# A change to a kernel

A Trainium2 kernel in Tile for eight cores. Each change is traced through the code before it is run; then its result is given, and at the end why.

## The inputs

From the reference program:

~~~python
kernel_name = 'mk_decoder_postln_d1_seqx_r8_54f964'
~~~

The reference program's inputs, by name, type and shape, before any split over the cores:

~~~text
x: bfloat16 [8, 128, 512]
ctx_4096: bfloat16 [8, 128, 512]
L0_attn_w_qkv: bfloat16 [512, 6144]
L0_attn_w_o: bfloat16 [4096, 512]
L0_xattn_Wq: bfloat16 [512, 4096]
L0_xattn_Wk: bfloat16 [512, 1024]
L0_xattn_Wv: bfloat16 [512, 1024]
L0_xattn_Wo: bfloat16 [4096, 512]
L0_xattn_q_norm_w: bfloat16 [128]
L0_xattn_k_norm_w: bfloat16 [128]
L0_ffn_w1q: bfloat16 [1376, 128]
L0_ffn_a1: bfloat16 [2, 512]
L0_ffn_b1: bfloat16 [1376, 2]
L0_ffn_w3q: bfloat16 [1376, 128]
L0_ffn_a3: bfloat16 [2, 512]
L0_ffn_b3: bfloat16 [1376, 2]
L0_ffn_w2q: bfloat16 [512, 344]
L0_ffn_a2: bfloat16 [2, 1376]
L0_ffn_b2: bfloat16 [512, 2]
~~~

## The kernel

This version passes the check below. Parts that the changes do not touch are left out, as marked.

~~~python
import numpy as np
import concourse.bass as bass
from concourse import mybir
from concourse.replica_groups import get_hbm_peer
A = mybir.ActivationFunctionType
ALU = mybir.AluOpType
AX = mybir.AxisListType
BF = mybir.dt.bfloat16
F32 = mybir.dt.float32
ALL = [list(range(8))]
NH, NKV, D, S, H = 32, 8, 128, 128, 512
FR = (128, 128, 88)
CH = 344
HT = 64
SELF = [(0, 0), (0, 1), (1, 0), (0, 2), (0, 3), (1, 1), (1, 2), (1, 3)]
CROSS = [(0, 0), (0, 1), (0, 2), (0, 3), (1, 0), (1, 1), (1, 2), (1, 3)]
LAT = {"PE": 0.2, "ACT": 0.19, "DVE": 0.16, "POOL": 0.13, "DMA": 1.25, "NET": 0.35}
NEAR, CLP, CLT = 0.12, 1.5, 0.3
class Plan:
    def __init__(self, cap, start):
        self.ops, self.cap, self.start = [], cap, start
        self.last, self.readers = {}, {}
    def op(self, engs, fn, r=(), w=(), a=(), lat=None, bias=0.0):
        if isinstance(engs, tuple):
            engs = [engs]
        i = len(self.ops)
        deps = set()
        for k in r:
            if k not in self.last:
                raise KeyError(k)
            deps.update(self.last[k])
        for k in w:
            deps.update(self.last.get(k, ()))
            deps.update(self.readers.get(k, ()))
        for k in r:
            self.readers.setdefault(k, []).append(i)
        for k in w:
            self.last[k] = [i]
            self.readers[k] = []
        deps.discard(i)
        self.ops.append(dict(engs=engs, fn=fn, deps=deps, a=list(a), touch=set(r) | set(w), lat=lat, bias=bias))
    def safe(self, i):
        done = list(self.done)
        held = dict(self.held)
        uses = dict(self.nuse)
        def run(j):
            done[j] = True
            for pool, key in self.ops[j]["a"]:
                held[pool] += 1
            for k in self.ops[j]["touch"]:
                if k in self.where:
                    uses[k] -= 1
                    if not uses[k]:
                        held[self.where[k]] -= 1
        def fits(j):
            o = self.ops[j]
            if not all(done[d] for d in o["deps"]):
                return False
            need = {}
            for pool, _ in o["a"]:
                need[pool] = need.get(pool, 0) + 1
            return all(held[p] + c <= self.cap[p] for p, c in need.items())
        run(i)
        left = [j for j in self.left if j != i]
        while any(held.values()):
            for x, j in enumerate(left):
                if fits(j):
                    run(j)
                    left.pop(x)
                    break
            else:
                return False
        return True
    def run(self):
        n = len(self.ops)
        self.where, self.nuse = {}, {}
        for o in self.ops:
            for pool, key in o["a"]:
                self.where[key] = pool
        for o in self.ops:
            for k in o["touch"]:
# ... lines 82 to 101 left out
        while left:
            cand = []
            for i in left:
# ... lines 105 to 111 left out
                for pool, c in need.items():
# ... lines 113 to 116 left out
                    ta = max(ta, sl[c - 1])
                if not ok:
                    continue
                best = None
                for e, d in o["engs"]:
                    t = max(ta, free[e])
                    for q in o["deps"]:
                        same = eng[q] == e
                        t = max(t, fin[q] + (0.03 if same else (self.ops[q]["lat"] or LAT[eng[q]])))
                    if best is None or t + d < best[1]:
                        best = (t, t + d, e)
                cand.append((best[0], best[1], best[2], i))
            while True:
                if not cand:
                    raise RuntimeError("no operation can start: " + str([(j, self.ops[j]["fn"].__name__, self.ops[j]["a"], [(d, self.ops[d]["fn"].__name__) for d in self.ops[j]["deps"] if not self.done[d]]) for j in left[:12]]) + str({p: (self.held[p], slots[p]) for p in self.cap if self.held[p]}) + str([k for k in self.slot if self.nuse[k]]))
# ... lines 132 to 141 left out
            o = self.ops[i]
            for pool, key in o["a"]:
                s = min((x, y) for y, x in enumerate(slots[pool]) if x is not None)[1]
                slots[pool][s] = None
                self.slot[key] = s
                self.held[pool] += 1
            fin[i], eng[i], self.done[i] = f, e, True
            free[e] = f
            left.remove(i)
# ... lines 151 to 161 left out
def input_shard_spec():
    m = (("core_a", "core_b"), None, None)
    return {
        "x": m,
        "ctx_4096": m,
        "L0_attn_w_o": ("hbm", None),
        "L0_xattn_Wq": (None, "hbm"),
        "L0_xattn_Wk": (None, "hbm"),
        "L0_xattn_Wv": (None, "hbm"),
        "L0_xattn_Wo": ("hbm", None),
    }
def kernel(tc, ins, outs):
    nc = tc.nc
    V, SC, G, PE, SP = nc.vector, nc.scalar, nc.gpsimd, nc.tensor, nc.sync
    pos = np.arange(S)
    rel = pos[:, None] - pos[None, :]
    dist = np.where(rel >= 0, np.sqrt(np.maximum(rel, 0)), 1e30).astype(np.float32)
    dist2 = np.stack([dist, dist / 16.0]).astype(np.float32)
    slopes = [float(2.0 ** (-(h + 1) / 4.0)) for h in range(16)]
    dist_d = nc.inline_tensor(dist2, name="dist_tab")
    ident_d = nc.inline_tensor(np.eye(128, dtype=np.float32), name="ident_tab")
    with (
        tc.sbuf_pool(name="const", bufs=1) as cp,
        tc.sbuf_pool(name="w", bufs=1) as wp,
        tc.sbuf_pool(name="act", bufs=1) as ap,
        tc.sbuf_pool(name="rot", bufs=2) as rp,
        tc.sbuf_pool(name="small", bufs=4) as sp,
        tc.psum_pool(name="pps", bufs=1) as pps,
        tc.psum_pool(name="pacc", bufs=1) as pacc,
    ):
        rcv = [ap.tile([128, 512], BF, name=f"rcv{i}") for i in range(2)]
        rch = [ap.tile([HT, 512], BF, name=f"rch{i}") for i in range(2)]
        rco = [ap.tile([HT, 512], F32, name=f"rco{i}") for i in range(2)]
        every = [[ap.tile([HT, 8, 256], BF, name=f"every{i}{c}") for c in range(2)] for i in range(2)]
        shared = [t[:] for t in rcv + rch + rco + every[0] + every[1]]
        with tc.collective(replica_groups=ALL, shared_outs=shared, sems=8) as cc:
            body(tc, ins, outs, cc, rcv, rch, rco, every, cp, wp, ap, rp, sp, pps, pacc,
                 dist_d, ident_d, slopes)
def body(tc, ins, outs, cc, rcv, rch, rco, every, cp, wp, ap, rp, sp, pps, pacc,
         dist_d, ident_d, slopes):
    nc = tc.nc
    V, SC, G, PE, SP = nc.vector, nc.scalar, nc.gpsimd, nc.tensor, nc.sync
    SC.preload_act_table_set("natural_log_exp_and_others")
    par = SP.partition_id() % 2
    xb = [ap.tile([128, 512], BF, name=f"xb{b}") for b in range(2)]
    cb = [ap.tile([128, 512], BF, name=f"cb{b}") for b in range(2)]
    SC.dma_start(out=xb[0][:], in_=ins["x"][0])
    ident_f = cp.tile([128, 128], F32, name="ident_f")
    SC.dma_start(out=ident_f[:], in_=ident_d[:])
    dist_s = cp.tile([128, 128], F32, name="dist_s")
    wqkv = ins["L0_attn_w_qkv"].rearrange("(k p) c -> p k c", p=128)
    wod = ins["L0_attn_w_o"].rearrange("(h p) c -> p h c", p=128)
    swkv = [wp.tile([128, 4, 2, 256], BF, name=f"swkv{i}") for i in range(2)]
    swq, swo, xwq, xwo = ([None] * 4 for _ in range(4))
    wk = wp.tile([128, 4, 512], BF, name="wk")
    wv = wp.tile([128, 4, 512], BF, name="wv")
    nw = sp.tile([128, 2], BF, name="nw", bufs=1)
    wqd = ins["L0_xattn_Wq"].rearrange("(k p) c -> p k c", p=128)
    wo2d = ins["L0_xattn_Wo"].rearrange("(h p) c -> p h c", p=128)
    def load_skv(i, j):
        SP.dma_start(out=swkv[i][:, :, j, :], in_=wqkv[:, :, bass.ds(par * 512 + (4096 + 1024 * j + 256 * i), 256)])
    def load_w(dst, g, key, src):
        dst[g] = wp.tile([128, 4, 512], BF, name=f"wt{P.slot[key]}")
        SP.dma_start(out=dst[g][:], in_=src)
    def load_dist():
        SP.dma_start(out=dist_s[:], in_=dist_d.rearrange("t p f -> p t f")[:, bass.ds(par, 1), :])
    def load_nw():
        SP.dma_start(out=nw[:, 0:1], in_=ins["L0_xattn_q_norm_w"].rearrange("(p o) -> p o", o=1))
        SP.dma_start(out=nw[:, 1:2], in_=ins["L0_xattn_k_norm_w"].rearrange("(p o) -> p o", o=1))
    fw = {n: wp.tile([128, 4, 3, 128], BF, name=f"fw{n}") for n in ("1", "3")}
    fbx = wp.tile([128, 2, 1376], BF, name="fbx")
    fw2 = wp.tile([128, 4, CH], BF, name="fw2")
    b2T = wp.tile([2, 512], BF, name="b2T")
    a13 = wp.tile([4, 512], BF, name="a13")
    a2 = wp.tile([2, 1376], BF, name="a2")
    G.memset(fbx[:], 0.0)
    def load_ffn(e):
        V.tensor_scalar(out=fw["1"][:, 0:1, 0, 0:1].rearrange("p a b -> p (a b)"), in0=rcv[0][:, 0:1], scalar1=0.0,
                        scalar2=None, op0=ALU.mult)
        for i, n in enumerate(("1", "3")):
            src = ins[f"L0_ffn_w{n}q"].rearrange("(c h) k -> h c k", c=4)
            for j in range(3):
                SP.dma_start(out=fw[n][0 : FR[j], :, j, :], in_=src[j * 128 : j * 128 + FR[j]])
        SP.dma_start(out=fw2[:], in_=ins["L0_ffn_w2q"].rearrange("(c p) k -> p c k", p=128))
        SP.dma_start(out=a13[0:2, :], in_=ins["L0_ffn_a1"][:, :])
        SP.dma_start(out=a13[2:4, :], in_=ins["L0_ffn_a3"][:, :])
        SP.dma_start(out=a2[:], in_=ins["L0_ffn_a2"][:, :])
        with nc.allow_non_contiguous_dma(reason="transposed low-rank factor"):
            for i, n in enumerate(("1", "3")):
                SP.dma_start(out=fbx[2 * i : 2 * i + 2, i, :], in_=ins[f"L0_ffn_b{n}"].rearrange("h r -> r h"))
            SP.dma_start(out=b2T[:], in_=ins["L0_ffn_b2"].rearrange("d r -> r d"))
    ident = cp.tile([128, 128], BF, name="ident")
    ones = cp.tile([128, 1], BF, name="ones")
    mhalf = cp.tile([128, 4], F32, name="mhalf")
    epst = {v: cp.tile([128, 1], F32, name=f"eps{i}") for i, v in enumerate((1e-5, 128e-6))}
    zt = cp.tile([128, 512], BF, name="zt")
    t13s = [ap.tile([128, HT], BF, name=f"t13{b}") for b in range(2)]
    V.memset(zt[:], 0.0)
    V.tensor_copy(out=ident[:], in_=ident_f[:])
# ... lines 261 to 266 left out
    def mk(names, shape, dt=BF):
        return [ap.tile(shape, dt, name=f"{names}{b}") for b in range(2)]
# ... lines 269 to 272 left out
    wqk = sp.tile([128, 1], F32, name="wqk", bufs=1)
    fwT = {n: ap.tile([128, 3, 4, 128], BF, name=f"fwT{n}") for n in ("1", "3")}
    w2T = ap.tile([128, 3, 512], BF, name="w2T")
    a13T = ap.tile([128, 4, 4], BF, name="a13T")
    a2T = ap.tile([128, 4, 3, 2], BF, name="a2T")
    SCL = float(D ** -0.5)
    UNITS = SELF + CROSS
# ... lines 280 to 285 left out
    P = Plan(cap, dict(PE=3.1, ACT=1.0, DVE=0.6, POOL=1.5, DMA=1.4, NET=0.0))
    T = {}
    def psum(key, shape, dt=F32):
        T[key] = pps.tile(shape, dt, name=f"ps{P.slot[key]}")
        return T[key]
    def buf(name, key, shape, dt=BF):
        pool = sp if name in ("nm", "sm", "r", "bs", "rq", "rst", "kss", "rk", "st", "mv", "lnr") else (
            rp if name in rot else ap)
        T[key] = pool.tile(shape, dt, name=f"{name}_{P.slot[key]}", bufs=1)
        return T[key]
    def copy(e, out, in_, scale=None):
        if e == "ACT":
            SC.activation(out=out, in_=in_, func=A.Copy, scale=1.0 if scale is None else scale)
        elif scale is None:
            V.tensor_copy(out=out, in_=in_)
        else:
            V.tensor_scalar(out=out, in0=in_, scalar1=scale, scalar2=None, op0=ALU.mult)
    def flat(t):
        return t.rearrange("p a b -> p (a b)")
# ... lines 305 to 307 left out
    def ld(key, dur, dst, src):
        P.op(("DMA", dur), lambda e: SP.dma_start(out=dst, in_=src), r=["lead"], w=[key])
# ... lines 310 to 315 left out
    for g in range(4):
        for key, dst, src in (
            (f"wq{g}", swq, wqkv[:, :, bass.ds(par * 2048 + 512 * g, 512)]),
            (f"wo{g}", swo, wod[:, 4 * g : 4 * g + 4, :]),
            (f"xwq{g}", xwq, wqd[:, :, 512 * g : 512 * g + 512]),
            (f"xwo{g}", xwo, wo2d[:, 4 * g : 4 * g + 4, :]),
        ):
            P.op(("DMA", 1.59), lambda e, g=g, dst=dst, key=key, src=src: load_w(dst, g, key, src), r=["lead"], w=[key],
                 a=[("wt", key)])
    P.op(("DMA", 0.2), lambda e: load_dist(), r=["lead"], w=["dist"])
    P.op(("DMA", 0.12), lambda e: load_nw(), r=["lead"], w=["nw"])
    ld("xb1", 0.4, xb[1][:], ins["x"][1])
    for b in range(2):
# ... lines 329 to 331 left out
    def transpose(src, dst, sk, dk, n=128, engs=EV16):
        pk = "p" + dk
        def pe(e):
            ps = psum(pk, [128, 4, n], BF)
            for k in range(4):
                PE.transpose(ps[:, k, :], src()[:, k * 128 : k * 128 + 128], ident[0:n, 0:n])
        P.op(("PE", 0.27), pe, r=[sk, "ident"], w=[pk], a=[("ps", pk)])
        P.op(engs, lambda e: copy(e, dst()[:], flat(T[pk][:])), r=[pk], w=[dk])
    def kv(b, i, split=False):
        w, key, pk = swkv[i], f"kv{b}{i}", f"pkv{b}{i}"
        def pe_k(e):
            ps = psum(pk, [128, 512])
            for j in range(2):
                for k in range(4):
                    PE.matmul(ps[:, j * 128 : j * 128 + 128], w[:, k, 0, j * 128 : j * 128 + 128],
                              xT[b][:, k * 128 : k * 128 + 128], start=k == 0, stop=k == 3)
        def pe_v(e):
            ps = psum(pk + "v", [128, 256]) if split else T[pk][:, 256:512]
            for k in range(4):
                PE.matmul(ps[:] if split else ps, xT[b][:, k * 128 : k * 128 + 128], w[:, k, 1, :],
                          start=k == 0, stop=k == 3)
        P.op(("PE", 0.53), pe_k, r=[f"xT{b}", f"wk{i}", "warm"], w=[pk], a=[("ps", pk)])
        if split:
            def ev_k(e):
                buf("skv", key, [128, 512])
                copy(e, T[key][:, 0:256], T[pk][:, 0:256])
            P.op([("DVE", 0.34)], ev_k, r=[pk], w=[key], a=[("skv", key)])
            P.op(("PE", 0.53), pe_v, r=[f"xT{b}", f"wv{i}"], w=[pk + "v"], a=[("ps", pk + "v")])
            P.op([("DVE", 0.34), ("ACT", 0.3)], lambda e: copy(e, T[key][:, 256:512], T[pk + "v"][:]), r=[pk + "v", key],
                 w=[key + "v"])
        else:
            P.op(("PE", 0.53), pe_v, r=[f"xT{b}", f"wv{i}"], w=[pk])
            def ev(e):
                buf("skv", key, [128, 512])
                copy(e, T[key][:], T[pk][:])
            P.op([("DVE", 0.6), ("ACT", 0.48)], ev, r=[pk], w=[key, key + "v"], a=[("skv", key)])
    def qproj(t):
        b, g = UNITS[t]
        cross = t >= 8
        src = x1T[b] if cross else xT[b]
        pk, key = f"pq{t}", f"qT{t}"
        def pe(hs):
            def f(e):
                w = xwq[g] if cross else swq[g]
                if 0 in hs:
                    psum(pk, [128, 512])
                for h in hs:
                    for k in range(4):
                        PE.matmul(T[pk][:, h * 128 : h * 128 + 128], w[:, k, h * 128 : h * 128 + 128],
                                  src[:, k * 128 : k * 128 + 128], start=k == 0, stop=k == 3)
            return f
        rr = [f"x1T{b}", f"xwq{g}"] if cross else [f"xT{b}", f"wq{g}"]
        P.op(("PE", 0.53), pe((0, 1)), r=rr, w=[pk], a=[("ps", pk)])
        P.op(("PE", 0.53), pe((2, 3)), r=rr, w=[pk])
        def ev(e):
            buf("qT", key, [128, 512])
            copy(e, T[key][:], T[pk][:], None if cross else SCL)
        P.op(EV32, ev, r=[pk], w=[key], a=[("qT", key)])
        if cross:
            def sq(e):
                buf("qsq", f"qsq{t}", [128, 512])
                (G if e == "POOL" else V).tensor_tensor(out=T[f"qsq{t}"][:], in0=T[key][:], in1=T[key][:], op=ALU.mult)
            def ss(e):
                psum(f"pss{t}", [128, 4])
                for h in range(4):
                    PE.matmul(T[f"pss{t}"][:, h : h + 1], T[f"qsq{t}"][:, h * 128 : h * 128 + 128], ones[:],
                              start=True, stop=True)
            P.op([("DVE", 0.335), ("POOL", 1.1)], sq, r=[key], w=[f"qsq{t}"], a=[("qsq", f"qsq{t}")])
            P.op(("PE", 0.1), ss, r=[f"qsq{t}"], w=[f"pss{t}"], a=[("ps", f"pss{t}")])
            rsqrt("rq", f"rq{t}", f"pss{t}", lambda: T[f"pss{t}"][:], 4, 128e-6)
    def rsqrt(name, key, src, ap_, n, eps, p=128, pool=False):
        rk = "t" + key
        def add(e):
            buf("rst", rk, [128, 4], F32)
            V.tensor_scalar(out=T[rk][0:p, 0:n], in0=ap_(), scalar1=eps, scalar2=None, op0=ALU.add)
        def pw(e):
            buf(name, key, [128, n], F32)
            G.tensor_tensor(out=T[key][0:p], in0=T[rk][0:p, 0:n], in1=mhalf[0:p, 0:n], op=ALU.pow)
        def ln(e):
            buf("rst", rk, [128, 4], F32)
            SC.activation(out=T[rk][0:p, 0:n], in_=ap_(), func=A.Ln, bias=epst[eps][0:p])
        def ex(e):
            buf(name, key, [128, n], F32)
            SC.activation(out=T[key][0:p], in_=T[rk][0:p, 0:n], func=A.Exp, scale=-0.5)
        if pool:
            P.op(("DVE", 0.07), add, r=[src], w=[rk], a=[("rst", rk)])
            P.op(("POOL", 0.52), pw, r=[rk], w=[key], a=[(name, key)])
        else:
            P.op(("ACT", 0.19), ln, r=[src], w=[rk], a=[("rst", rk)])
            P.op(("ACT", 0.1), ex, r=[rk], w=[key], a=[(name, key)])
    def scale_rows(e, out, in_, r, hs, n):
        if e == "POOL":
            a, z = hs[0], hs[-1] + 1
            G.tensor_tensor(out=out[:, a:z, :], in0=in_[:, a:z, :],
                            in1=r[:, a:z].unsqueeze(2).broadcast_to([128, z - a, n]), op=ALU.mult)
        else:
            for h in hs:
                V.tensor_scalar(out=out[:, h, :], in0=in_[:, h, :], scalar1=r[:, h : h + 1], scalar2=None, op0=ALU.mult)
    def self_unit(t):
        b, g = UNITS[t]
        qk, kk, i = f"qT{t}", f"kv{b}{g // 2}", g % 2
        sk = f"ps{t}"
        def pe_s(e):
            psum(sk, [128, 512])
            for h in range(4):
                PE.matmul(T[sk][:, h * 128 : h * 128 + 128], T[qk][:, h * 128 : h * 128 + 128],
                          T[kk][:, i * 128 : i * 128 + 128], start=True, stop=True)
        P.op(("PE", 0.27), pe_s, r=[qk, kk], w=[sk], a=[("ps", sk)])
        def biased(e):
            buf("sb", f"sb{t}", [128, 4, 128], F32)
            for h in range(4):
                V.scalar_tensor_tensor(out=T[f"sb{t}"][:, h, :], in0=dist_s[:], scalar=-slopes[4 * g + h],
                                       in1=T[sk][:, h * 128 : h * 128 + 128], op0=ALU.mult, op1=ALU.add)
        def mx(e):
            buf("nm", f"nm{t}", [128, 4], F32)
            V.tensor_reduce(out=T[f"nm{t}"][:], in_=T[f"sb{t}"][:], axis=AX.X, op=ALU.max, negate=True)
        P.op(("DVE", 0.81), biased, r=[sk, "dist"], w=[f"sb{t}"], a=[("sb", f"sb{t}")])
        P.op(("DVE", 0.6), mx, r=[f"sb{t}"], w=[f"nm{t}"], a=[("nm", f"nm{t}")])
        def ex(j):
            def f(e):
                if j == 0:
                    buf("P", f"P{t}", [128, 4, 128])
                    buf("sm", f"sm{t}", [128, 4], F32)
                for h in (2 * j, 2 * j + 1):
                    SC.activation(out=T[f"P{t}"][:, h, :], in_=T[f"sb{t}"][:, h, :], func=A.Exp,
                                  bias=T[f"nm{t}"][:, h : h + 1], accum_out=T[f"sm{t}"][:, h : h + 1])
            return f
        P.op(("ACT", 0.78), ex(0), r=[f"sb{t}", f"nm{t}"], w=[f"P{t}", f"sm{t}"], a=[("P", f"P{t}"), ("sm", f"sm{t}")])
        P.op(("ACT", 0.78), ex(1), r=[f"sb{t}", f"nm{t}"], w=[f"P{t}", f"sm{t}"])
        def rc(e):
            buf("r", f"r{t}", [128, 4], F32)
            buf("Pn", f"Pn{t}", [128, 4, 128])
            V.reciprocal(out=T[f"r{t}"][:], in_=T[f"sm{t}"][:])
        def sc_d(e):
            scale_rows(e, T[f"Pn{t}"], T[f"P{t}"], T[f"r{t}"], (2, 3), 128)
        def sc_p(e):
            scale_rows(e, T[f"Pn{t}"], T[f"P{t}"], T[f"r{t}"], (0, 1), 128)
        P.op(("DVE", 0.1), rc, r=[f"sm{t}"], w=[f"r{t}", f"Pn{t}"],
             a=[("r", f"r{t}"), ("Pn", f"Pn{t}")])
        P.op([("DVE", 0.34), ("POOL", 0.57)], sc_d, r=[f"P{t}", f"r{t}", f"Pn{t}"], w=[f"Pn{t}_d"])
        P.op([("DVE", 0.34), ("POOL", 0.57)], sc_p, r=[f"P{t}", f"r{t}", f"Pn{t}"], w=[f"Pn{t}_p"])
        def pe_t(e):
            psum(f"pt{t}", [128, 512], BF)
            for h in range(4):
                PE.transpose(T[f"pt{t}"][:, h * 128 : h * 128 + 128], T[f"Pn{t}"][:, h, :], ident[:])
        P.op(("PE", 0.27), pe_t, r=[f"Pn{t}", f"Pn{t}_d", f"Pn{t}_p"], w=[f"pt{t}"], a=[("ps", f"pt{t}")])
        def ev_t(e):
            buf("PT", f"PT{t}", [128, 512])
            copy(e, T[f"PT{t}"][:], T[f"pt{t}"][:])
        P.op(EV16, ev_t, r=[f"pt{t}"], w=[f"PT{t}"], a=[("PT", f"PT{t}")])
        def pe_pv(e):
            psum(f"pv{t}", [128, 512])
            PE.matmul(T[f"pv{t}"][:], T[kk][:, 256 + i * 128 : 384 + i * 128], T[f"PT{t}"][:], start=True, stop=True)
        P.op(("PE", 0.27), pe_pv, r=[f"PT{t}", kk, kk + "v"], w=[f"pv{t}"], a=[("ps", f"pv{t}")])
        out_unit(t)
    def out_unit(t):
        b, g = UNITS[t]
        wkey = f"wo{g}" if t < 8 else f"xwo{g}"
        ak = f"acc{t // 8}{b}"
        def ev(e):
            buf("oT", f"oT{t}", [128, 512])
            copy(e, T[f"oT{t}"][:], T[f"pv{t}"][:])
        P.op(EV32, ev, r=[f"pv{t}"], w=[f"oT{t}"], a=[("oT", f"oT{t}")])
        def pe(hs):
            def f(e):
                w = swo[g] if t < 8 else xwo[g]
                if g == 0 and 0 in hs:
                    T[ak] = pacc.tile([128, 512], F32, name=f"acc{P.slot[ak]}")
                for h in hs:
                    PE.matmul(T[ak][:], T[f"oT{t}"][:, h * 128 : h * 128 + 128], w[:, h, :],
                              start=g == 0 and h == 0, stop=g == 3 and h == 3)
            return f
        P.op(("PE", 0.53), pe((0, 1)), r=[f"oT{t}", wkey], w=[ak], a=[("acc", ak)] if g == 0 else [])
        P.op(("PE", 0.53), pe((2, 3)), r=[f"oT{t}", wkey], w=[ak])
    def cross_unit(t):
        b, g = UNITS[t]
        qk = f"qT{t}"
        for i in range(2):
            sk, a, z = f"ps{t}_{i}", 2 * i, 2 * i + 2
            def pe_s(e, i=i, sk=sk):
                psum(sk, [128, 2, 256])
                for j in range(2):
                    h = 2 * i + j
                    PE.matmul(T[sk][:, j, :], T[qk][:, h * 128 : h * 128 + 128], kTx[b][:, g, :], start=True, stop=True)
            P.op(("PE", 0.27), pe_s, r=[qk, f"kTx{b}0", f"kTx{b}1"], w=[sk], a=[("ps", sk)])
            def mx(e, i=i, sk=sk):
                buf("nm", f"nm{t}_{i}", [128, 2], F32)
                V.tensor_reduce(out=T[f"nm{t}_{i}"][:], in_=T[sk][:], axis=AX.X, op=ALU.max, negate=True)
            P.op(("DVE", 0.6), mx, r=[sk], w=[f"nm{t}_{i}"], a=[("nm", f"nm{t}_{i}")])
            def bs(e, i=i, a=a, z=z):
                buf("bs", f"bs{t}_{i}", [128, 2], F32)
                V.tensor_tensor(out=T[f"bs{t}_{i}"][:], in0=T[f"nm{t}_{i}"][:], in1=T[f"rq{t}"][:, a:z], op=ALU.mult)
            P.op(("DVE", 0.08), bs, r=[f"nm{t}_{i}", f"rq{t}"], w=[f"bs{t}_{i}"], a=[("bs", f"bs{t}_{i}")])
            def ex(e, i=i, a=a, sk=sk):
                buf("P", f"P{t}_{i}", [128, 2, 256])
                buf("sm", f"sm{t}_{i}", [128, 2], F32)
                for j in range(2):
                    SC.activation(out=T[f"P{t}_{i}"][:, j, :], in_=T[sk][:, j, :], func=A.Exp,
                                  bias=T[f"bs{t}_{i}"][:, j : j + 1], scale=T[f"rq{t}"][:, a + j : a + j + 1],
                                  accum_out=T[f"sm{t}_{i}"][:, j : j + 1])
            P.op(("ACT", 1.09), ex, r=[sk, f"bs{t}_{i}", f"rq{t}"], w=[f"P{t}_{i}", f"sm{t}_{i}", f"ex{t}_{i}"],
                 a=[("P", f"P{t}_{i}"), ("sm", f"sm{t}_{i}")])
            def rc(e, i=i):
                buf("r", f"r{t}_{i}", [128, 2], F32)
                V.reciprocal(out=T[f"r{t}_{i}"][:], in_=T[f"sm{t}_{i}"][:])
            P.op(("DVE", 0.09), rc, r=[f"sm{t}_{i}"], w=[f"r{t}_{i}"], a=[("r", f"r{t}_{i}")])
            def sc(e, i=i):
                buf("Pn", f"Pn{t}_{i}", [128, 2, 256])
                scale_rows(e, T[f"Pn{t}_{i}"], T[f"P{t}_{i}"], T[f"r{t}_{i}"], (0, 1), 256)
            P.op([("POOL", 1.0), ("DVE", 0.4)], sc, r=[f"P{t}_{i}", f"r{t}_{i}"], w=[f"Pn{t}_{i}"],
                 a=[("Pn", f"Pn{t}_{i}")])
        def pe_t(e):
            psum(f"pt{t}", [128, 2, 2, 2, 128], BF)
            for i in range(2):
                for kb in range(2):
                    for j in range(2):
                        PE.transpose(T[f"pt{t}"][:, i, kb, j, :], T[f"Pn{t}_{i}"][:, j, kb * 128 : kb * 128 + 128], ident[:])
        P.op(("PE", 0.53), pe_t, r=[f"Pn{t}_0", f"Pn{t}_1"], w=[f"pt{t}"], a=[("ps", f"pt{t}")])
        for i in range(2):
            def ev_t(e, i=i):
                buf("PT", f"PT{t}_{i}", [128, 2, 256])
                copy(e, flat(T[f"PT{t}_{i}"][:]), T[f"pt{t}"][:, i].rearrange("p a b c -> p (a b c)"))
            P.op(EV16, ev_t, r=[f"pt{t}"], w=[f"PT{t}_{i}"], a=[("PT", f"PT{t}_{i}")])
        def pe_pv(e):
            psum(f"pv{t}", [128, 512])
            for i in range(2):
                for kb in range(2):
                    PE.matmul(T[f"pv{t}"][:, i * 256 : i * 256 + 256], vx[b][:, kb, g * 128 : g * 128 + 128],
                              T[f"PT{t}_{i}"][:, kb, :], start=kb == 0, stop=kb == 1)
        P.op(("PE", 0.53), pe_pv, r=[f"PT{t}_0", f"PT{t}_1", f"vx{b}0", f"vx{b}1"], w=[f"pv{t}"], a=[("ps", f"pv{t}")])
        out_unit(t)
    def peers(sends):
        for arm in tc.SwitchCoreId([mybir.EngineType.Pool], n=128):
            p = get_hbm_peer(arm.pa)
            sends(arm.logical % 2, p.peer_pid, p.peer_routing_id, p.peer_dma_mask, arm.pa)
    def allreduce_send(i, src, dst):
        def f(h, pid, rid, mask, pa):
            cc.remote_dma(dst[:], src[:], remote_sem=cc.sems[i], pid=pid, routing_id=rid, dma_engine_mask=mask)
        peers(f)
    def scatter_send(i, src, own, dst, dsto):
        def f(h, pid, rid, mask, pa):
            o = (1 - h) * HT
            cc.remote_dma(dst[:], src[o : o + HT, :], remote_sem=cc.sems[i], pid=pid, routing_id=rid, dma_engine_mask=mask)
            o = h * HT
            cc.remote_dma(dsto[:], own[o : o + HT, :], remote_sem=cc.sems[i], pid=pa.pnc, routing_id=pa.rid,
                          dma_engine_mask=mask)
        peers(f)
    def layernorm(k, zk, zap, p, out, ok, pool):
        def bn(e):
            buf("st", f"st{k}", [128, 6], F32)
            V.bn_stats(out=T[f"st{k}"][0:p], in_=zap())
        def ag(e):
            buf("mv", f"mv{k}", [128, 2], F32)
            V.bn_aggr(out=T[f"mv{k}"][0:p], in_=T[f"st{k}"][0:p])
        P.op(("DVE", 0.6), bn, r=[zk], w=[f"st{k}"], a=[("st", f"st{k}")])
        P.op(("DVE", 0.08), ag, r=[f"st{k}"], w=[f"mv{k}"], a=[("mv", f"mv{k}")])
        rsqrt("lnr", f"lnr{k}", f"mv{k}", lambda: T[f"mv{k}"][0:p, 1:2], 1, 1e-5, p, pool)
        def nout(e):
            V.tensor_scalar(out=out()[:], in0=zap(), scalar1=T[f"mv{k}"][0:p, 0:1], scalar2=T[f"lnr{k}"][0:p],
                            op0=ALU.subtract, op1=ALU.mult)
        if out is not None:
            P.op(("DVE", 0.46), nout, r=[zk, f"mv{k}", f"lnr{k}"], w=[ok])
    def reduce_ln(k):
        b = k % 2
        ak, res, rk = (f"acc0{b}", xb, f"xb{b}") if k < 2 else (f"acc1{b}", x1, f"x1{b}")
        def snd(e):
            buf("snd", f"snd{k}", [128, 512])
            copy(e, T[f"snd{k}"][:], T[ak][:])
        def add(e):
            buf("lnt", f"lnt{k}", [128, 512], F32)
            V.tensor_tensor(out=T[f"lnt{k}"][:], in0=T[ak][:], in1=res[b][:], op=ALU.add)
        P.op(("ACT", 0.48), snd, r=[ak], w=[f"snd{k}"], a=[("snd", f"snd{k}")])
        P.op(("DVE", 0.6), add, r=[ak, rk], w=[f"lnt{k}"], a=[("lnt", f"lnt{k}")])
        if k < 2:
            P.op(("POOL", 0.2), lambda e: allreduce_send(k, T[f"snd{k}"], rcv[b]), r=[f"snd{k}"], w=[f"go{k}"], lat=0.37)
            P.op(("DMA", 0.3), lambda e: None, r=[f"go{k}", f"snd{k}"], w=[f"fly{k}"], lat=0.2)
            P.op(("POOL", 0.05), lambda e: cc.wait_inc(cc.sems[k], 16, acquire=[rcv[b][:]]), r=[f"fly{k}"],
                 w=[f"rcv{k}"], lat=0.15)
            def zadd(e):
                V.tensor_tensor(out=T[f"lnt{k}"][:], in0=T[f"lnt{k}"][:], in1=rcv[b][:], op=ALU.add)
            P.op(("DVE", 0.6), zadd, r=[f"rcv{k}"], w=[f"lnt{k}"])
            layernorm(k, f"lnt{k}", lambda: T[f"lnt{k}"][:], 128, lambda: x1[b], f"x1{b}", False)
        else:
            P.op(("POOL", 0.25), lambda e: scatter_send(k, T[f"snd{k}"], T[f"lnt{k}"], rch[b], rco[b]),
                 r=[f"snd{k}", f"lnt{k}"], w=[f"go{k}"], lat=0.37)
            P.op(("DMA", 0.45), lambda e: None, r=[f"go{k}", f"snd{k}", f"lnt{k}"], w=[f"fly{k}"], lat=0.2)
            P.op(("POOL", 0.05), lambda e: cc.wait_inc(cc.sems[k], 32, acquire=[rch[b][:], rco[b][:]]),
                 r=[f"fly{k}", f"lnt{k}"], w=[f"rcv{k}"], lat=0.15)
            def zadd(e):
                buf("lnz", f"lnz{k}", [HT, 512], F32)
                V.tensor_tensor(out=T[f"lnz{k}"][:], in0=rco[b][:], in1=rch[b][:], op=ALU.add)
            P.op(("DVE", 0.6), zadd, r=[f"rcv{k}"], w=[f"lnz{k}"], a=[("lnz", f"lnz{k}")])
            layernorm(k, f"lnz{k}", lambda: T[f"lnz{k}"][:], HT, lambda: x2[b], f"x2{b}", True)
    def nwts(e):
        V.tensor_tensor(out=wqk[:], in0=nw[:, 0:1], in1=nw[:, 1:2], op=ALU.mult)
        V.tensor_scalar(out=wqk[:], in0=wqk[:], scalar1=float(np.sqrt(128.0)), scalar2=None, op0=ALU.mult)
    def xk(b, t):
        src, sk = ((cT, f"cT{b}"), (x1T, f"x1T{b}"))[t]
        n = f"{b}{t}"
        def pe(e):
            psum("pxk" + n, [128, 512])
            for k in range(4):
                PE.matmul(T["pxk" + n][:], src[b][:, k * 128 : k * 128 + 128], wk[:, k, :], start=k == 0, stop=k == 3)
        P.op(("PE", 1.05), pe, r=[sk, "xwk"], w=["pxk" + n], a=[("ps", "pxk" + n)])
        def ev(e):
            buf("kn", "kn" + n, [128, 4, 128])
            copy(e, flat(T["kn" + n][:]), T["pxk" + n][:])
        P.op(EV32, ev, r=["pxk" + n], w=["kn" + n], a=[("kn", "kn" + n)])
        def sq(e):
            buf("ksq", "ksq" + n, [128, 4, 128])
            (G if e == "POOL" else V).tensor_tensor(out=T["ksq" + n][:], in0=T["kn" + n][:], in1=T["kn" + n][:], op=ALU.mult)
        def rd(e):
            buf("kss", "kss" + n, [128, 4], F32)
            V.tensor_reduce(out=T["kss" + n][:], in_=T["ksq" + n][:], axis=AX.X, op=ALU.add)
        P.op([("DVE", 0.335), ("POOL", 1.1)], sq, r=["kn" + n], w=["ksq" + n], a=[("ksq", "ksq" + n)])
        P.op(("DVE", 0.6), rd, r=["ksq" + n], w=["kss" + n], a=[("kss", "kss" + n)])
        rsqrt("rk", "rk" + n, "kss" + n, lambda: T["kss" + n][:], 4, 128e-6)
        def kk(e):
            buf("kk", "kk" + n, [128, 4, 128])
            scale_rows(e, T["kk" + n], T["kn" + n], T["rk" + n], (0, 1, 2, 3), 128)
        P.op([("POOL", 1.0), ("DVE", 0.6)], kk, r=["kn" + n, "rk" + n], w=["kk" + n], a=[("kk", "kk" + n)])
        def tr(e):
            psum("pkt" + n, [128, 512], BF)
            for h in range(4):
                PE.transpose(T["pkt" + n][:, h * 128 : h * 128 + 128], T["kk" + n][:, h, :], ident[:])
        P.op(("PE", 0.27), tr, r=["kk" + n], w=["pkt" + n], a=[("ps", "pkt" + n)])
        def ev2(e):
            V.tensor_scalar(out=kTx[b][:, :, t * 128 : t * 128 + 128],
                            in0=T["pkt" + n][:].rearrange("p (a b) -> p a b", b=128),
                            scalar1=wqk[:], scalar2=None, op0=ALU.mult)
        P.op(("DVE", 0.4), ev2, r=["pkt" + n, "wqk"], w=[f"kTx{b}{t}"])
    def xv(b, t):
        src, sk = ((cT, f"cT{b}"), (x1T, f"x1T{b}"))[t]
        n = f"{b}{t}"
        def pe(e):
            psum("pxv" + n, [128, 512])
            for k in range(4):
                PE.matmul(T["pxv" + n][:], src[b][:, k * 128 : k * 128 + 128], wv[:, k, :], start=k == 0, stop=k == 3)
        P.op(("PE", 1.05), pe, r=[sk, "xwv"], w=["pxv" + n], a=[("ps", "pxv" + n)])
        P.op(EV32, lambda e: copy(e, vx[b][:, t, :], T["pxv" + n][:]), r=["pxv" + n], w=[f"vx{b}{t}"])
    def prep():
        for n in ("1", "3"):
            for j in range(3):
                r, pk = FR[j], f"pw{n}{j}"
                def pe(e, n=n, j=j, r=r, pk=pk):
                    psum(pk, [128, 4, r], BF)
                    for c in range(4):
                        PE.transpose(T[pk][:, c, :], fw[n][0:r, c, j, :], ident[0:r, 0:r])
                P.op(("PE", 0.27), pe, r=["ffw"], w=[pk], a=[("ps", pk)])
                P.op(EV16, lambda e, n=n, j=j, r=r, pk=pk: copy(e, fwT[n][:, j, :, 0:r], T[pk][:]), r=[pk],
                     w=[f"fwT{n}{j}"])
        for j in range(3):
            r, pk = FR[j], f"pw2{j}"
            def pe(e, j=j, r=r, pk=pk):
                psum(pk, [128, 512], BF)
                for c in range(4):
                    PE.transpose(T[pk][0:r, c * 128 : c * 128 + 128], fw2[:, c, j * 128 : j * 128 + r], ident[:])
            P.op(("PE", 0.27), pe, r=["ffw"], w=[pk], a=[("ps", pk)])
            P.op(EV16, lambda e, j=j, r=r, pk=pk: copy(e, w2T[0:r, j, :], T[pk][0:r, :]), r=[pk], w=[f"w2T{j}"])
        def pa(e):
            psum("pa13", [128, 4, 4], BF)
            for k in range(4):
                PE.transpose(T["pa13"][:, k, :], a13[:, k * 128 : k * 128 + 128], ident[0:4, 0:4])
        P.op(("PE", 0.1), pa, r=["ffw"], w=["pa13"], a=[("ps", "pa13")])
        P.op([("DVE", 0.1)], lambda e: copy(e, a13T[:], T["pa13"][:]), r=["pa13"], w=["a13T"])
        def pa2(e):
            psum("pa2", [128, 4, 3, 2], BF)
            for c in range(4):
                for j in range(3):
                    o = c * CH + j * 128
                    PE.transpose(T["pa2"][0 : FR[j], c, j, :], a2[:, o : o + FR[j]], ident[0:2, 0:2])
        def ea2(e):
            V.tensor_copy(out=a2T[:, :, 0:2, :], in_=T["pa2"][:, :, 0:2, :])
            V.tensor_copy(out=a2T[0:88, :, 2, :], in_=T["pa2"][0:88, :, 2, :])
        P.op(("PE", 0.44), pa2, r=["ffw"], w=["pa2"], a=[("ps", "pa2")])
        P.op([("DVE", 0.2)], ea2, r=["pa2"], w=["a2T"])
    def ffn(b):
        def fold(e):
            psum(f"pf{b}", [128, HT])
            for k in range(4):
                PE.matmul(T[f"pf{b}"][:], x2[b][:, k * 128 : k * 128 + 128], ident[0:HT, 0:HT], start=k == 0, stop=k == 3)
        P.op(("PE", 0.2), fold, r=[f"x2{b}"], w=[f"pf{b}"], a=[("ps", f"pf{b}")])
        def exf(e):
            buf("xf", f"xf{b}", [128, HT])
            copy(e, T[f"xf{b}"][:], T[f"pf{b}"][:])
        P.op([("ACT", 0.2), ("DVE", 0.15)], exf, r=[f"pf{b}"], w=[f"xf{b}"], a=[("xf", f"xf{b}")])
        def xt(e):
            psum(f"px2T{b}", [128, 4, HT], BF)
            for k in range(4):
                PE.transpose(T[f"px2T{b}"][:, k, :], x2[b][:, k * 128 : k * 128 + 128], ident[0:HT, 0:HT])
        def ext(e):
            buf("x2T", f"x2T{b}", [128, 4 * HT])
            copy(e, T[f"x2T{b}"][:], flat(T[f"px2T{b}"][:]))
        P.op(("PE", 0.2), xt, r=[f"x2{b}"], w=[f"px2T{b}"], a=[("ps", f"px2T{b}")])
        P.op([("DVE", 0.2), ("ACT", 0.3)], ext, r=[f"px2T{b}"], w=[f"x2T{b}"], a=[("x2T", f"x2T{b}")])
        def pl(e):
            psum(f"pl{b}", [4, HT])
            for k in range(4):
                PE.matmul(T[f"pl{b}"][:], a13T[:, k, :], T[f"x2T{b}"][:, k * HT : k * HT + HT], start=k == 0, stop=k == 3)
        P.op(("PE", 0.2), pl, r=[f"x2T{b}", "a13T"], w=[f"pl{b}"], a=[("ps", f"pl{b}")])
        P.op(("DVE", 0.12), lambda e: V.tensor_scalar(out=t13s[b][0:4, :], in0=T[f"pl{b}"][:], scalar1=0.5, scalar2=None,
                                                      op0=ALU.mult), r=[f"pl{b}"], w=[f"t13{b}"])
        for j in range(3):
            n, pk = FR[j], f"ph{b}{j}"
            def base(e, j=j, n=n, pk=pk):
                psum(pk, [128, 2, 4, HT])
                for i, m in enumerate(("1", "3")):
                    for c in range(4):
                        PE.matmul(T[pk][0:n, i, c, :], fwT[m][:, j, c, 0:n], T[f"xf{b}"][:],
                                  start=i == 0 and c == 0, stop=False)
            def low(e, j=j, n=n, pk=pk):
                for i in range(2):
                    for c in range(4):
                        o = c * CH + j * 128
                        PE.matmul(T[pk][0:n, i, c, :], fbx[:, i, o : o + n], t13s[b][:], start=False,
                                  stop=i == 1 and c == 3)
            P.op(("PE", 0.43), base, r=[f"xf{b}", f"fwT1{j}", f"fwT3{j}"], w=[pk], a=[("ps", pk)])
            P.op(("PE", 0.35), low, r=[f"t13{b}", "ffw"], w=[pk])
            ek, gk, g2k, fk = f"fe{b}{j}", f"gg{b}{j}", f"g2{b}{j}", f"gf{b}{j}"
            def th(e, n=n, pk=pk, ek=ek):
                buf("fe", ek, [128, 4, HT], F32)
                SC.activation(out=T[ek][0:n], in_=T[pk][0:n, 0], func=A.Silu)
            def m2(e, n=n, pk=pk, ek=ek, gk=gk):
                buf("gg", gk, [128, 4, HT])
                V.tensor_tensor(out=T[gk][0:n], in0=T[ek][0:n], in1=T[pk][0:n, 1], op=ALU.mult)
            def a1(e, n=n, gk=gk, g2k=g2k):
                buf("g2", g2k, [128, 2, HT])
                V.tensor_tensor(out=T[g2k][0:n], in0=T[gk][0:n, 0:2, :], in1=T[gk][0:n, 2:4, :], op=ALU.add)
            def a2_(e, n=n, g2k=g2k, fk=fk):
                buf("gf", fk, [128, HT])
                V.tensor_tensor(out=T[fk][0:n], in0=T[g2k][0:n, 0, :], in1=T[g2k][0:n, 1, :], op=ALU.add)
            P.op(("ACT", 0.27), th, r=[pk, "silu"], w=[ek], a=[("fe", ek)])
            P.op(("DVE", 0.33), m2, r=[pk, ek], w=[gk], a=[("gg", gk)])
            P.op(("DVE", 0.13), a1, r=[gk], w=[g2k], a=[("g2", g2k)])
            P.op(("DVE", 0.1), a2_, r=[g2k], w=[fk], a=[("gf", fk)])
        def y0(e):
            psum(f"py{b}", [HT, 512])
            PE.matmul(T[f"py{b}"][:], ident[0:HT, 0:HT], x2[b][:], start=True, stop=False)
        P.op(("PE", 0.32), y0, r=[f"x2{b}"], w=[f"py{b}"], a=[("ps", f"py{b}")])
        for j in range(3):
            n = FR[j]
            def low2(e, j=j, n=n):
                if j == 0:
                    psum(f"pl2{b}", [2, HT])
                for c in range(4):
                    PE.matmul(T[f"pl2{b}"][:], a2T[0:n, c, j, :], T[f"gg{b}{j}"][0:n, c, :],
                              start=j == 0 and c == 0, stop=j == 2 and c == 3)
            def yy(e, j=j, n=n):
                PE.matmul(T[f"py{b}"][:], T[f"gf{b}{j}"][0:n], w2T[0:n, j, :], start=False, stop=False)
            P.op(("PE", 0.2), low2, r=[f"gg{b}{j}", "a2T"], w=[f"pl2{b}"], a=[("ps", f"pl2{b}")] if j == 0 else [])
            P.op(("PE", 0.32), yy, r=[f"gf{b}{j}", f"w2T{j}"], w=[f"py{b}"])
        def t2(e):
            buf("t2", f"t2{b}", [2, HT])
            V.tensor_scalar(out=T[f"t2{b}"][:], in0=T[f"pl2{b}"][:], scalar1=0.5, scalar2=None, op0=ALU.mult)
        P.op(("DVE", 0.1), t2, r=[f"pl2{b}"], w=[f"t2{b}"], a=[("t2", f"t2{b}")])
        P.op(("PE", 0.32), lambda e: PE.matmul(T[f"py{b}"][:], T[f"t2{b}"][:], b2T[:], start=False, stop=True),
             r=[f"t2{b}", "ffw"], w=[f"py{b}"])
        y = [ap.tile([HT, 256], BF, name=f"y{b}{c}") for c in range(2)]
        k = 4 + b
        layernorm(k, f"py{b}", lambda: T[f"py{b}"][:], HT, None, None, True)
        for c in range(2):
            def nout(e, c=c):
                V.tensor_scalar(out=y[c][:], in0=T[f"py{b}"][:, c * 256 : c * 256 + 256], scalar1=T[f"mv{k}"][0:HT, 0:1],
                                scalar2=T[f"lnr{k}"][0:HT], op0=ALU.subtract, op1=ALU.mult)
            def gather(e, c=c):
                inc = cc.remote_dma_broadcast_einops(every[b][c][:], y[c][:], remote_sem=cc.sems[4 + 2 * b + c],
                                                     repeat="R p f -> S p R f")
                assert inc == 16
            def store(e, c=c):
                od = outs[0].rearrange("(i b) (h p) f -> b h p i f", b=2, h=2)
                ev = every[b][c][:].rearrange("p (i h) f -> p h i f", h=2)
                SP.dma_start(out=od[b, 0][:, :, c * 256 : c * 256 + 256], in_=ev[:, 0])
                SC.dma_start(out=od[b, 1][:, :, c * 256 : c * 256 + 256], in_=ev[:, 1])
            n = f"{b}{c}"
            P.op(("DVE", 0.39), nout, r=[f"py{b}", f"mv{k}", f"lnr{k}"], w=["y" + n])
            P.op(("POOL", 0.1), gather, r=["y" + n], w=["ga" + n], lat=0.37)
            P.op(("DMA", 0.75), lambda e: None, r=["ga" + n], w=["gf" + n], lat=0.2)
            P.op(("POOL", 0.05), lambda e, c=c: cc.wait_inc(cc.sems[4 + 2 * b + c], 16, acquire=[every[b][c][:]]),
                 r=["gf" + n], w=["out" + n], lat=0.15)
            P.op(("ACT", 0.06), store, r=["out" + n], w=["sq" + n], lat=1.2)
            P.op(("DMA", 0.8), lambda e: None, r=["sq" + n], w=["st" + n])
    def warm(i, n):
        w = [pps.tile([128, 512], F32, name=f"ps{i + j}") for j in range(2)]
        for j in range(n):
            PE.matmul(w[j % 2][:], zt[:, 0:128], zt[:], start=True, stop=True)
    tr = transpose
    tr(lambda: xb[0], lambda: xT[0], "xb0", "xT0", engs=[("DVE", 0.33)])
    P.op(("PE", 0.8), lambda e: warm(4, 3), r=["pxT0"], w=["warm"])
    kv(0, 0, split=True)
    qproj(0)
    self_unit(0)
    qproj(1)
    self_unit(1)
    tr(lambda: xb[1], lambda: xT[1], "xb1", "xT1")
    kv(1, 0)
    qproj(2)
    self_unit(2)
    kv(0, 1)
    for t in (3, 4):
        qproj(t)
        self_unit(t)
    reduce_ln(0)
    qproj(5)
    self_unit(5)
    kv(1, 1)
    for t in (6, 7):
        qproj(t)
        self_unit(t)
    reduce_ln(1)
    P.op(("DVE", 0.27), nwts, r=["nw"], w=["wqk"])
    P.op(("DVE", 0.1), load_ffn, r=["rcv0", "rcv1"], w=["ffreq"])
    P.op(("DMA", 6.5), lambda e: None, r=["ffreq"], w=["ffw"], lat=1.3)
    for b in range(2):
        tr(lambda b=b: cb[b], lambda b=b: cT[b], f"cb{b}", f"cT{b}")
        tr(lambda b=b: x1[b], lambda b=b: x1T[b], f"x1{b}", f"x1T{b}")
        for t in range(2):
            xk(b, t)
            xv(b, t)
        for g in range(4):
            qproj(8 + 4 * b + g)
            cross_unit(8 + 4 * b + g)
        reduce_ln(2 + b)
    P.op(("ACT", 1.3), lambda e: SC.preload_act_table_set("silu_and_others"),
         r=[f"ex{t}_{i}" for t in range(8, 16) for i in range(2)], w=["silu"])
    prep()
    ffn(0)
    ffn(1)
    warm(0, 4)
    E = mybir.EngineType
    with tc.manual_schedule(engines={E.PE, E.Activation, E.DVE, E.Pool, E.SP}):
        P.run()
    globals()["LAST_PLAN"] = P
~~~

## The check

Each version is built for the chip and then run in the instruction-level simulator with its race detector on. The run must end, and the outputs must be finite and agree with the reference within bounds. A version can fail by a data race, a semaphore race, a deadlock, NaN or inf, wrong values, a read of memory that it has not written, or a refusal by the build. The simulator fills memory that was never written with NaN and refuses most reads of bytes that still belong to an earlier tile. Tile gives a tile its slot at its first write; tiles of one tag take their slots in the order in which the code first writes them, while other ready work may be reordered; a deadlock over slots is found when the kernel is built.

## Change 1, to the kernel above

~~~diff
--- before.py
+++ after.py
@@ -1,6 +1,7 @@
 import numpy as np
 import concourse.bass as bass
 from concourse import mybir
+from concourse.libnrt import PhysicalAddress, get_dma_mask_from_physical, logical_to_physical_core_id
 from concourse.replica_groups import get_hbm_peer
 A = mybir.ActivationFunctionType
 ALU = mybir.AluOpType
@@ -398,7 +399,7 @@
                               start=True, stop=True)
             P.op([("DVE", 0.335), ("POOL", 1.1)], sq, r=[key], w=[f"qsq{t}"], a=[("qsq", f"qsq{t}")])
             P.op(("PE", 0.1), ss, r=[f"qsq{t}"], w=[f"pss{t}"], a=[("ps", f"pss{t}")])
-            rsqrt("rq", f"rq{t}", f"pss{t}", lambda: T[f"pss{t}"][:], 4, 128e-6)
+            rsqrt("rq", f"rq{t}", f"pss{t}", lambda: T[f"pss{t}"][:], 4, 128e-6, pool=t >= 12)
     def rsqrt(name, key, src, ap_, n, eps, p=128, pool=False):
         rk = "t" + key
         def add(e):
@@ -415,7 +416,7 @@
             SC.activation(out=T[key][0:p], in_=T[rk][0:p, 0:n], func=A.Exp, scale=-0.5)
         if pool:
             P.op(("DVE", 0.07), add, r=[src], w=[rk], a=[("rst", rk)])
-            P.op(("POOL", 0.52), pw, r=[rk], w=[key], a=[(name, key)])
+            P.op(("POOL", 0.52 if n == 1 else 1.0), pw, r=[rk], w=[key], a=[(name, key)])
         else:
             P.op(("ACT", 0.19), ln, r=[src], w=[rk], a=[("rst", rk)])
             P.op(("ACT", 0.1), ex, r=[rk], w=[key], a=[(name, key)])
@@ -750,17 +751,26 @@
             ek, gk, g2k, fk = f"fe{b}{j}", f"gg{b}{j}", f"g2{b}{j}", f"gf{b}{j}"
             def th(e, n=n, pk=pk, ek=ek):
                 buf("fe", ek, [128, 4, HT], F32)
-                SC.activation(out=T[ek][0:n], in_=T[pk][0:n, 0], func=A.Silu)
+                if b == 0:
+                    SC.activation(out=T[ek][0:n], in_=T[pk][0:n, 0], func=A.Tanh, scale=0.5)
+                else:
+                    SC.activation(out=T[ek][0:n], in_=T[pk][0:n, 0], func=A.Silu)
+            def m1(e, n=n, pk=pk, ek=ek):
+                V.scalar_tensor_tensor(out=T[ek][0:n], in0=T[ek][0:n], scalar=1.0, in1=T[pk][0:n, 0],
+                                       op0=ALU.add, op1=ALU.mult)
             def m2(e, n=n, pk=pk, ek=ek, gk=gk):
                 buf("gg", gk, [128, 4, HT])
-                V.tensor_tensor(out=T[gk][0:n], in0=T[ek][0:n], in1=T[pk][0:n, 1], op=ALU.mult)
+                V.scalar_tensor_tensor(out=T[gk][0:n], in0=T[ek][0:n], scalar=0.5 if b == 0 else 1.0,
+                                       in1=T[pk][0:n, 1], op0=ALU.mult, op1=ALU.mult)
             def a1(e, n=n, gk=gk, g2k=g2k):
                 buf("g2", g2k, [128, 2, HT])
                 V.tensor_tensor(out=T[g2k][0:n], in0=T[gk][0:n, 0:2, :], in1=T[gk][0:n, 2:4, :], op=ALU.add)
             def a2_(e, n=n, g2k=g2k, fk=fk):
                 buf("gf", fk, [128, HT])
                 V.tensor_tensor(out=T[fk][0:n], in0=T[g2k][0:n, 0, :], in1=T[g2k][0:n, 1, :], op=ALU.add)
-            P.op(("ACT", 0.27), th, r=[pk, "silu"], w=[ek], a=[("fe", ek)])
+            P.op(("ACT", 0.27), th, r=[pk, "tanh" if b == 0 else "silu"], w=[ek, f"act{ek}"], a=[("fe", ek)])
+            if b == 0:
+                P.op(("DVE", 0.33), m1, r=[pk], w=[ek])
             P.op(("DVE", 0.33), m2, r=[pk, ek], w=[gk], a=[("gg", gk)])
             P.op(("DVE", 0.13), a1, r=[gk], w=[g2k], a=[("g2", g2k)])
             P.op(("DVE", 0.1), a2_, r=[g2k], w=[fk], a=[("gf", fk)])
@@ -793,21 +803,25 @@
             def nout(e, c=c):
                 V.tensor_scalar(out=y[c][:], in0=T[f"py{b}"][:, c * 256 : c * 256 + 256], scalar1=T[f"mv{k}"][0:HT, 0:1],
                                 scalar2=T[f"lnr{k}"][0:HT], op0=ALU.subtract, op1=ALU.mult)
+            n = f"{b}{c}"
             def gather(e, c=c):
-                inc = cc.remote_dma_broadcast_einops(every[b][c][:], y[c][:], remote_sem=cc.sems[4 + 2 * b + c],
-                                                     repeat="R p f -> S p R f")
-                assert inc == 16
+                sem = cc.sems[4 + 2 * b + c]
+                for arm in tc.SwitchCoreId([mybir.EngineType.Pool], n=128):
+                    r = arm.logical % 8
+                    chip = [PhysicalAddress.from_phys(logical_to_physical_core_id(arm.logical - r + i)) for i in range(8)]
+                    masks = [get_dma_mask_from_physical(a.phys, chip[0].phys) for a in chip]
+                    cc.remote_dma(every[b][c][:, r, :], y[c][:], remote_sem=sem, pid=chip[0].pnc,
+                                  routing_id=chip[0].rid, dma_engine_mask=masks[r])
+                    if r == 0:
+                        cc.wait_inc(sem, sum(bin(m).count("1") for m in masks), acquire=[every[b][c][:]])
             def store(e, c=c):
                 od = outs[0].rearrange("(i b) (h p) f -> b h p i f", b=2, h=2)
                 ev = every[b][c][:].rearrange("p (i h) f -> p h i f", h=2)
                 SP.dma_start(out=od[b, 0][:, :, c * 256 : c * 256 + 256], in_=ev[:, 0])
                 SC.dma_start(out=od[b, 1][:, :, c * 256 : c * 256 + 256], in_=ev[:, 1])
-            n = f"{b}{c}"
             P.op(("DVE", 0.39), nout, r=[f"py{b}", f"mv{k}", f"lnr{k}"], w=["y" + n])
-            P.op(("POOL", 0.1), gather, r=["y" + n], w=["ga" + n], lat=0.37)
-            P.op(("DMA", 0.75), lambda e: None, r=["ga" + n], w=["gf" + n], lat=0.2)
-            P.op(("POOL", 0.05), lambda e, c=c: cc.wait_inc(cc.sems[4 + 2 * b + c], 16, acquire=[every[b][c][:]]),
-                 r=["gf" + n], w=["out" + n], lat=0.15)
+            P.op(("POOL", 0.2), gather, r=["y" + n], w=["ga" + n], lat=0.37)
+            P.op(("DMA", 0.2), lambda e: None, r=["ga" + n], w=["out" + n], lat=0.35)
             P.op(("ACT", 0.06), store, r=["out" + n], w=["sq" + n], lat=1.2)
             P.op(("DMA", 0.8), lambda e: None, r=["sq" + n], w=["st" + n])
     def warm(i, n):
@@ -851,12 +865,15 @@
             qproj(8 + 4 * b + g)
             cross_unit(8 + 4 * b + g)
         reduce_ln(2 + b)
-    P.op(("ACT", 1.3), lambda e: SC.preload_act_table_set("silu_and_others"),
-         r=[f"ex{t}_{i}" for t in range(8, 16) for i in range(2)], w=["silu"])
+    P.op(("ACT", 1.3), lambda e: SC.preload_act_table_set("exp_and_others"),
+         r=[f"lnr{k}" for k in range(2)] + [f"rk{b}{t}" for b in range(2) for t in range(2)]
+         + [f"rq{t}" for t in range(8, 12)], w=["tanh"])
     prep()
     ffn(0)
+    P.op(("ACT", 1.3), lambda e: SC.preload_act_table_set("silu_and_others"),
+         r=[f"ex{t}_{i}" for t in range(8, 16) for i in range(2)] + [f"actfe0{j}" for j in range(3)], w=["silu"])
     ffn(1)
-    warm(0, 4)
+    warm(0, 6)
     E = mybir.EngineType
     with tc.manual_schedule(engines={E.PE, E.Activation, E.DVE, E.Pool, E.SP}):
         P.run()
~~~

### Trace

1. Hunks in order.
- Import: three address helpers.
- `qproj`: `rsqrt(..., pool=t >= 12)`, touching tags `rst` and `rq` for units 12 to 15.
- `rsqrt`: a planning duration only.
- `ffn`: Tanh plus a new DVE op `m1` for b=0; `m2` becomes scalar_tensor_tensor; new key `act{ek}`; PSUM tile `ph{b}{j}` gains a reader.
- `gather`: the broadcast becomes one `remote_dma` per core into slice `every[b][c][:, r, :]` at `chip[0]`. The wait on `cc.sems[4 + 2 * b + c]` moves inside, under `if r == 0`. The separate wait op goes.
- Tail: a table preload for `exp_and_others`, the silu preload moved behind `ffn(0)`, and `warm(0, 6)`.

2. Pool rsqrt. For t=12, `add` runs on VectorE and reads `pss12` [128,4] from PSUM into `rst`, adding 128e-6. `pw` on GpSimd then reads `rst` and `mhalf[0:128, 0:4]`, both SBUF. `mhalf` is [128,4], so n=4 fits exactly. GpSimd touches no PSUM, as the Trainium skill's PSUM page demands. The fill of `mhalf` is in omitted lines, but `layernorm(..., True)` already uses column 0 as the exponent. Whether columns 1 to 3 are filled rests on an unseen line. The plan orders `pss12`, `trq12`, `rq12` through their keys.

3. Tanh algebra. With x in `T[pk][0:n, 0]`, Tanh gives tanh(x/2). `m1` makes (tanh + 1)·x. `m2` multiplies by 0.5 and by the second half of `ph`, giving x·sigmoid(x)·x3. For b=1 the scalar is 1.0 and `ek` holds Silu. Values agree.

4. Operands of `m1` and `m2`. Each has one SBUF input (`fe`, fp32 [n,4,64]) and one PSUM input, within the one-PSUM-input limit. `m1` writes in place with identical indices. `ph` is 2·4·64·4 = 2048 bytes, one bank. `fe` starts at partition 0 like `ph`. No operand is illegal.

5. Could `m2` run ahead of `m1`? `m1` has `r=[pk], w=[ek]`, so it depends on `th` through `last[ek]`. `m2` reads `ek`, whose last writer is then `m1`. The slot count includes `m1` through `touch`. For j=0, 1, 2 the order is th, m1, m2. Data order is kept.

6. Table sets. `exp_and_others` holds exp and tanh by the Trainium skill's ScalarE page. Could a Ln run after the preload? Ln users on ScalarE are lnr0, lnr1, rk00 to rk11 and rq8 to rq11; all appear in `r`. rq12 to rq15, lnr2 and lnr3 take `pool=True`, and ffn's layernorms do too. Remaining Exps of the cross units are legal in that set. The silu preload reads every `ex{t}_{i}` and `actfe00..02`, which precede it in plan order, so no KeyError and no Tanh after the switch. This closes with those read lists.

7. `warm(0, 6)`: j runs 0 to 5, alternating ps0 and ps1, each with `start=True` from `zt`, which is memset. Two extra matmuls of the same kind change no live result.

8. Semaphore count of the gather. Eight senders, r=0 to 7, each with `masks[r]`, target core 0's `sem`. Core 0 waits for the sum of the eight popcounts. `scatter_send` uses two sends and 32, so a mask in that path counts 16. If every mask has 16 bits the sum is 128 = 8·16. If increments follow mask bits, the sum also agrees. With a narrower mask and a fixed increment of 16 it would be met early; the Trainium skill does not say how a remote mask counts. The builder method is unseen too, so this stays a possibility only.

9. Deadlock? Core 0's GpSimd stops in `gather` until eight sends arrive. The other cores reach the same point after the same scatters and waits, and need nothing that core 0 issues later. For 00, 01, 10 and 11 the sends precede the wait in each arm. No cycle.

10. Source and destination indices: `y[c][:]` is [64,256]; `every[b][c][:, r, :]` is [64,256]; r=0 fills slot 0 and r=7 fills slot 7. Core 0 thus has all eight slots written before its store, since `acquire=[every[b][c][:]]` precedes it.

11. Who writes `every` on cores 1 to 7? The old `remote_dma_broadcast_einops` filled it on every core. Now `pid=chip[0].pnc, routing_id=chip[0].rid` names one target for all senders. On r=3, `every[0][0]` receives no bytes: its own slot 3 goes to core 0. No other printed line writes `every`, and it is a distinct tile in the collective's shared list.

12. Do those cores read it? `store` has no test on r. It issues `SP.dma_start(... in_=ev[:, 0])` and `SC.dma_start(... in_=ev[:, 1])` on every core, reading all 64·8·256 elements. Only r=0 has a wait; r=1 to 7 fall through the arm. So seven cores copy four unwritten tiles each to `outs[0]`, whose view covers the full output. Uninitialised bytes are NaN in the simulator and a read of them is a failure by the stated check. Only a check that ignored cores 1 to 7 altogether would let this through, and no printed line shows that.

13. Ranking. The certain fault by the printed lines is the unguarded store of never-written `every` tiles on cores 1 to 7, on any schedule. The mask count is only possible. The table, algebra and Pool changes hold. The forecast is a failure by reading unwritten memory, with real doubt over whether the non-root cores are examined.

Verdict before the run: it reads memory that it has not written, or goes out of bounds (chance of passing: 42 in 100).

### Result

The version read memory that it had not written, or went out of bounds.

~~~text
concourse.bass_interp.WorkerFailure: Worker process crashed during simulation: 2 (exit code 1), 3 (exit code 1), 4 (exit code 1), 7 (exit code 1), 8 (exit code 1)
Worker 2 raised RuntimeError: Attempt to read data for sbuf tensor every00_121 (id: 12) accessed memory that's uninitialized
(The other workers' errors are in this exception's `raised`, and on stderr.)
~~~

## Trying a fix

Steps 11 and 12 found it: every00_121 is `every[0][0]`, tile number 121 with id 12; workers 2, 3, 4, 7 and 8 crashed, and the printed error is worker 2's. `pid=chip[0].pnc` gives one destination while every core stores, so each core needs all eight slices and its own count.

~~~diff
--- before.py
+++ after.py
@@ -810,9 +810,9 @@
                     r = arm.logical % 8
                     chip = [PhysicalAddress.from_phys(logical_to_physical_core_id(arm.logical - r + i)) for i in range(8)]
-                    masks = [get_dma_mask_from_physical(a.phys, chip[0].phys) for a in chip]
-                    cc.remote_dma(every[b][c][:, r, :], y[c][:], remote_sem=sem, pid=chip[0].pnc,
-                                  routing_id=chip[0].rid, dma_engine_mask=masks[r])
-                    if r == 0:
-                        cc.wait_inc(sem, sum(bin(m).count("1") for m in masks), acquire=[every[b][c][:]])
+                    masks = [get_dma_mask_from_physical(a.phys, chip[r].phys) for a in chip]
+                    for a in chip:
+                        cc.remote_dma(every[b][c][:, r, :], y[c][:], remote_sem=sem, pid=a.pnc, routing_id=a.rid,
+                                      dma_engine_mask=get_dma_mask_from_physical(chip[r].phys, a.phys))
+                    cc.wait_inc(sem, sum(bin(m).count("1") for m in masks), acquire=[every[b][c][:]])
             def store(e, c=c):
                 od = outs[0].rearrange("(i b) (h p) f -> b h p i f", b=2, h=2)
~~~

Every receiver gets slots 0 to 7 from eight direct sends and announces the sum of the masks that its senders use, so both halves of `store` read written bytes after the full count. The direct sends and computed masks stay. The risk is the number of increments per mask and routes that the failing version never used; values in columns 1 to 3 of `mhalf` are a second doubt. Both weigh less than the closed fault. Chance of passing: 76 in 100.

The patched version passed the check.

The pass (the patched version was not run on a chip) confirms that direct sends into all eight cores, with the summed mask counts, feed every `store`. It cures the fault but gives up the single target: each core now issues eight sends per tile, not one. "tile number 121" is a guess: the message gives only the name `every00_121` and id 12. A guard on `store` was not tried, and no run tested the other hunks alone.

## Why change 1 failed

The rule that decides the case is the check's own: a read of never-written memory fails. Before the change, the broadcast with `repeat=` pushed every sender's slice to every receiver, at 2 increments from each sender, and `wait_inc(..., 16, ...)` held each core's `store` back until they had landed. With one target, the join of the arms only pads the other arms' counts, which brings no data. On a chip (not run) core 0's result would be untouched and the others would likely copy stale bytes.

The trace in hindsight. The forecast was right, by the right cause. Steps 11 and 12 decided it.

Step 9 is false: "Core 0's GpSimd stops in `gather` until eight sends arrive". By default `wait_inc` executes nothing and holds no engine; later accesses to the buffers in `acquire=` wait. Its conclusion, that there is no deadlock, still holds.

The result settles whether cores other than 0 are examined for uninitialised reads: they are. Whether their output values are compared is not shown. Step 8's doubt about the mask count is closed for the simulator, since in the patched version core 0 still waits for the same sum over the same masks, and each other core for its own. Step 2 left columns 1 to 3 of `mhalf` to an omitted line; the patched version keeps the `pool=t >= 12` path, so the pass covers it.

To carry over. When a broadcast to all cores becomes a push to one, check each core's remaining reads of the destination: every reader on a core that no longer receives needs a writer or a guard.
